# A change to a kernel

A Trainium2 kernel in Tile for eight cores. Each change is traced through the code before it is run; then its result is given, and at the end why.

## The inputs

From the reference program:

~~~python
kernel_name = 'mk_xattn_ffn_d2_seqx_r8_1f18a5'
~~~

The reference program's inputs, by name, type and shape, before any split over the cores:

~~~text
x: bfloat16 [8, 128, 128]
ctx_768: bfloat16 [8, 128, 96]
L0_xattn_Wq: bfloat16 [128, 128]
L0_xattn_bq: bfloat16 [128]
L0_xattn_Wkv: bfloat16 [256, 96]
L0_xattn_bkv: bfloat16 [256]
L0_xattn_Wo: bfloat16 [128, 128]
L0_xattn_bo: bfloat16 [128]
L0_ffn_router_w: bfloat16 [8, 128]
L0_ffn_expert_fc: bfloat16 [8, 128, 512]
L0_ffn_expert_proj: bfloat16 [8, 128, 512]
L1_xattn_Wq: bfloat16 [128, 128]
L1_xattn_bq: bfloat16 [128]
L1_xattn_Wk: bfloat16 [96, 128]
L1_xattn_bk: bfloat16 [128]
L1_xattn_Wv: bfloat16 [96, 128]
L1_xattn_bv: bfloat16 [128]
L1_xattn_Wo: bfloat16 [128, 128]
L1_xattn_bo: bfloat16 [128]
L1_ffn_Wg: bfloat16 [128, 8]
L1_ffn_bg: bfloat16 [8]
L1_ffn_W1: bfloat16 [8, 128, 256]
L1_ffn_b1: bfloat16 [8, 256]
L1_ffn_W2: bfloat16 [8, 256, 128]
L1_ffn_b2: bfloat16 [8, 128]
~~~

## The kernel

This version passes the check below.

~~~python
import math
import concourse.tile as tile
from concourse import bass, mybir
BF = mybir.dt.bfloat16
F32 = mybir.dt.float32
U32 = mybir.dt.uint32
ALU = mybir.AluOpType
ACT = mybir.ActivationFunctionType
AX = mybir.AxisListType
ENG = mybir.EngineType
WARM = True
def input_shard_spec():
    b = ("core_a", "core_b", "hbm")
    return {"x": (b, None, None), "ctx_768": (b, None, None)}
def kernel(tc, ins, outs):
    nc = tc.nc
    out = outs[0]
    pe, dve, act, pool = nc.tensor, nc.vector, nc.scalar, nc.gpsimd
    mm = pe.matmul
    with (
        tc.sbuf_pool(name="sb", bufs=1) as sb,
        tc.sbuf_pool(name="wk", bufs=2) as wk,
        tc.psum_pool(name="pbig", bufs=3) as pbig,
        tc.psum_pool(name="psm", bufs=2) as psm,
        tc.psum_pool(name="pacc", bufs=2) as pacc,
        tc.psum_pool(name="pdum", bufs=1) as pdum,
        tc.manual_schedule(engines={ENG.PE, ENG.DVE, ENG.Activation, ENG.Pool, ENG.SP}),
    ):
        def T(shape, dt, name):
            return sb.tile(shape, dt, name=name)
        def small(shape, dt, name):
            return psm.tile(shape, dt, name=name, tag="small")
        def bank(shape, name):
            return pbig.tile(shape, F32, name=name, tag="big")
        ident = T([128, 128], BF, "ident")
        ones = T([128, 512], BF, "ones")
        eps = T([128, 1], F32, "eps")
        iota8 = T([128, 8], F32, "iota8")
        v1 = [T([128, 16, 9], BF, f"v1_{i}") for i in range(2)]
        wkp = [T([96, 4, 136], BF, f"wkp{i}") for i in range(2)]
        bkp = [T([1, 4, 136], BF, f"bkp{i}") for i in range(2)]
        e8 = T([8, 8, 128], BF, "e8")
        xs = T([128, 128], BF, "xs")
        ctx = T([128, 96], BF, "ctx")
        wkv = T([128, 2, 96], BF, "wkv")
        wq0 = T([128, 128], BF, "wq0")
        wo0 = T([128, 128], BF, "wo0")
        rw = T([8, 128], BF, "rw")
        fc = T([128, 8, 512], BF, "fc")
        proj = T([128, 8, 512], BF, "proj")
        wq1 = T([128, 128], BF, "wq1")
        wk1 = T([96, 128], BF, "wk1")
        wv1 = T([96, 128], BF, "wv1")
        wo1 = T([128, 128], BF, "wo1")
        wg = T([128, 8], BF, "wg")
        w1 = T([128, 8, 256], BF, "w1")
        w2 = T([128, 8, 2, 128], BF, "w2")
        b1 = T([8, 256], BF, "b1")
        row = T([1, 2048 + 64], BF, "row")
        ROW = {}
        off = 0
        for n, w in (("L0_xattn_bkv", 256), ("L0_xattn_bq", 128), ("L0_xattn_bo", 128), ("L1_xattn_bk", 128), ("L1_xattn_bv", 128),
                     ("L1_xattn_bq", 128), ("L1_xattn_bo", 128), ("L1_ffn_bg", 8), ("L1_ffn_b2", 1024)):
            ROW[n] = row[0:1, off:off + w]
            off += w
        def ldrow(n):
            src = ins[n][:] if len(ins[n].shape) == 1 else ins[n][:].flatten()
            nc.sync.dma_start(out=ROW[n], in_=src.unsqueeze(0))
        nc.sync.dma_start(out=xs[:], in_=ins["x"][0])
        act.dma_start(out=ctx[:], in_=ins["ctx_768"][0])
        nc.sync.dma_start(out=wkv[:], in_=ins["L0_xattn_Wkv"].rearrange("(a p) c -> p a c", p=128))
        act.dma_start(out=wq0[:], in_=ins["L0_xattn_Wq"][:, :])
        act.preload_act_table_set("natural_log_exp_and_others")
        ldrow("L0_xattn_bkv")
        ldrow("L0_xattn_bq")
        nc.sync.dma_start(out=wo0[:], in_=ins["L0_xattn_Wo"][:, :])
        ldrow("L0_xattn_bo")
        nc.sync.dma_start(out=rw[:], in_=ins["L0_ffn_router_w"][:, :])
        nc.sync.dma_start(out=wk1[:], in_=ins["L1_xattn_Wk"][:, :])
        nc.sync.dma_start(out=wv1[:], in_=ins["L1_xattn_Wv"][:, :])
        ldrow("L1_xattn_bk")
        ldrow("L1_xattn_bv")
        nc.sync.dma_start(out=wq1[:], in_=ins["L1_xattn_Wq"][:, :])
        ldrow("L1_xattn_bq")
        ldrow("L1_xattn_bo")
        nc.sync.dma_start(out=wo1[:], in_=ins["L1_xattn_Wo"][:, :])
        nc.sync.dma_start(out=wg[:], in_=ins["L1_ffn_Wg"][:, :])
        ldrow("L1_ffn_bg")
        nc.sync.dma_start(out=b1[:], in_=ins["L1_ffn_b1"][:, :])
        ldrow("L1_ffn_b2")
        dve.memset(ones[:], 1.0)
        pool.memset(ident[:], 1.0)
        pool.affine_select(out=ident[:], in_=ident[:], compare_op=ALU.is_equal, fill=0.0, base=0,
                           pattern=[[-1, 128]], channel_multiplier=1)
        dve.memset(eps[:], 1e-5)
        for i in range(2):
            dve.memset(wkp[i][:], 0.0)
            dve.memset(bkp[i][:], 0.0)
            dve.memset(v1[i][:, :, 8:9], 1.0)
        for e in range(0, 8, 2):
            pool.dma_start(out=proj[:, e:e + 2], in_=ins["L0_ffn_expert_proj"][e:e + 2].rearrange("e d h -> d e h"))
        for e in range(0, 8, 2):
            pool.dma_start(out=fc[:, e:e + 2], in_=ins["L0_ffn_expert_fc"][e:e + 2].rearrange("e d h -> d e h"))
        def lhs_pad(t, v):
            f = t.rearrange("c v k -> c (v k)")
            return f[:, 128 * v:128 * v + 128]
        dum = pdum.tile([128, 512], F32, name="dum")
        def warm(n, w=128):
            if WARM:
                for _ in range(n):
                    mm(dum[:, 0:w], lhsT=ones[:, 0:128], rhs=ones[:, 0:w], start=True, stop=True)
        def transpose_ps(src, rows, cols, name="tp"):
            ps = small([cols, rows], BF, name)
            pe.transpose(ps[:], src, ident[:rows, :rows])
            return ps
        def copy(eng, out_, in_):
            if eng is act:
                act.copy(out=out_, in_=in_)
            else:
                eng.tensor_copy(out=out_, in_=in_)
        def transpose(src, rows, cols, name, eng=dve):
            ps = transpose_ps(src, rows, cols)
            dst = T([cols, rows], BF, name)
            copy(eng, dst[:], ps[:])
            return dst
        def stats(src):
            st = wk.tile([128, 6], F32, name="st", tag="st")
            dve.bn_stats(out=st[:], in_=src)
            mv = wk.tile([128, 2], F32, name="mv", tag="mv")
            dve.bn_aggr(out=mv[:], in_=st[:])
            lg = wk.tile([128, 1], F32, name="lg", tag="lg")
            act.activation(lg[:], mv[:, 1:2], ACT.Ln, bias=eps[:])
            rs = wk.tile([128, 1], F32, name="rs", tag="rs")
            act.activation(rs[:], lg[:], ACT.Exp, scale=-0.5)
            return mv, rs
        def normalize(src, mv, rs, name):
            xn = T([128, 128], BF, "xn" + name)
            dve.tensor_scalar(out=xn[:], in0=src, scalar1=mv[:, 0:1], scalar2=rs[:], op0=ALU.subtract, op1=ALU.mult)
            return transpose(xn[:], 128, 128, "xT" + name)
        def keys(i, bk):
            kps = bank([128, 4, 128], "kps")
            for v in range(4):
                mm(kps[:, v], lhsT=lhs_pad(wkp[i][:], v), rhs=ctxT[:], start=True, stop=False)
                mm(kps[:, v], lhsT=lhs_pad(bkp[i][:], v), rhs=ones[0:1, 0:128], start=False, stop=True)
            k = T([128, 4, 128], BF, f"kexp{i}")
            act.copy(out=k[:].rearrange("r v m -> r (v m)"), in_=kps[:].rearrange("r v m -> r (v m)"))
            return k
        def values(i, w, b, eng):
            vps = small([128, 16, 8], F32, "vps")
            mm(vps[:], lhsT=ctxT[:], rhs=w, start=True, stop=False)
            mm(vps[:], lhsT=ones[0:1, 0:128], rhs=b, start=False, stop=True)
            copy(eng, v1[i][:, :, 0:8], vps[:])
        warm(8, 512)
        mv, rs = stats(xs[:])
        ctxT = transpose(ctx[:], 128, 96, "ctxT", act)
        ps = small([96, 2, 128], BF, "tp2")
        for a in range(2):
            pe.transpose(ps[:, a], wkv[:, a], ident[:])
        wkvh = ps[:].rearrange("c a (h k j) -> c (a h) k j", h=8, k=2)
        def pad_dst(t):
            return t.rearrange("c v (q k) -> c v q k", k=8)[:, :, 0:16:4, :]
        act.copy(out=pad_dst(wkp[0][:]), in_=wkvh[:, :, 0, :].rearrange("c (p v) j -> c v p j", v=4))
        wv0 = T([96, 16, 8], BF, "wv0")
        act.copy(out=wv0[:], in_=wkvh[:, :, 1, :])
        bkv = ROW["L0_xattn_bkv"].rearrange("o (h k j) -> o h k j", h=16, k=2)
        pool.tensor_copy(out=pad_dst(bkp[0][:]), in_=bkv[:, :, 0, :].rearrange("o (p v) j -> o v p j", v=4))
        ps = transpose_ps(wq0[:], 128, 128)
        wq0T = T([128, 128], BF, "wq0T")
        xT = normalize(xs[:], mv, rs, "0")
        dve.tensor_copy(out=wq0T[:], in_=ps[:])
        kexp0 = keys(0, None)
        values(0, wv0[:].rearrange("c h j -> c (h j)"), bkv[:, :, 1, :], act)
        tasks = []
        def bg(n=1):
            for _ in range(min(n, len(tasks))):
                tasks.pop(0)()
        projT = T([128, 8, 4, 128], BF, "projT")
        def proj_task(e, eng):
            def f():
                p_ = small([128, 4, 128], BF, "tpp")
                for c in range(4):
                    pe.transpose(p_[:, c], proj[:, e, c * 128:(c + 1) * 128], ident[:])
                copy(eng, projT[:, e].rearrange("h c d -> h (c d)"), p_[:].rearrange("h c d -> h (c d)"))
            return f
        def attention(xT, wqT, bq, kexp, v, hook):
            qps = small([128, 128], F32, "qps")
            mm(qps[:], lhsT=bq, rhs=ones[0:1, 0:128], start=True, stop=False)
            mm(qps[:], lhsT=wqT, rhs=xT[:], start=False, stop=True)
            q = wk.tile([128, 128], BF, name="q", tag="q")
            dve.tensor_copy(out=q[:], in_=qps[:])
            O = pacc.tile([128, 16, 9], F32, name="O", tag="acc")
            def scores(p):
                S = bank([128, 4, 128], "S")
                r = slice(32 * p, 32 * p + 32)
                for i in range(4):
                    mm(S[:, i], lhsT=kexp[r, i, :], rhs=q[r, :], start=True, stop=True)
                return S
            S = [scores(0), scores(1)]
            PT = []
            for p in range(4):
                pt = wk.tile([128, 512], BF, name="PT", tag="PT", bufs=4)
                act.activation(pt[:], S[p][:].rearrange("k v q -> k (v q)"), ACT.Exp, scale=1.0 / math.sqrt(8.0))
                PT.append(pt)
                if p + 2 < 4:
                    S.append(scores(p + 2))
                hook(p)
                if p:
                    av(O, PT[p - 1], v, p - 1)
            av(O, PT[3], v, 3)
            rec = wk.tile([128, 16], F32, name="rec", tag="rec")
            dve.reciprocal(out=rec[:], in_=O[:, :, 8])
            On = wk.tile([128, 16, 8], BF, name="On", tag="On")
            dve.tensor_tensor(out=On[:], in0=O[:, :, 0:8], in1=rec[:].unsqueeze(2).to_broadcast([128, 16, 8]), op=ALU.mult)
            return On
        def av(O, pt, v, p):
            for i in range(4):
                mm(O[:, 4 * p + i, :], lhsT=pt[:, i * 128:(i + 1) * 128], rhs=v[:, 4 * p + i, :], start=True, stop=True)
        tasks += [proj_task(e, dve) for e in range(5)]
        wo0T = T([128, 128], BF, "wo0T")
        rwT = T([128, 8], BF, "rwT")
        def hook0(p):
            if p == 0:
                copy(dve, wo0T[:], transpose_ps(wo0[:], 128, 128)[:])
                copy(dve, rwT[:], transpose_ps(rw[:], 8, 128)[:])
            bg(1)
        On = attention(xT, wq0T[:], ROW["L0_xattn_bq"], kexp0, v1[0], hook0)
        x1 = pacc.tile([128, 128], F32, name="x1", tag="acc")
        mm(x1[:], lhsT=ident[:], rhs=xs[:], start=True, stop=False)
        mm(x1[:], lhsT=ones[0:1, 0:128], rhs=ROW["L0_xattn_bo"], start=False, stop=False)
        oT = transpose(On[:].rearrange("q h j -> q (h j)"), 128, 128, "oT0")
        mm(x1[:], lhsT=oT[:], rhs=wo0T[:], start=False, stop=True)
        bg(5)
        tasks += [proj_task(e, act) for e in range(5, 8)]
        bg(2)
        mv, rs = stats(x1[:])
        xT = normalize(x1[:], mv, rs, "1")
        acc = wk.tile([128, 128], F32, name="acc", tag="xacc", bufs=3)
        act.copy(out=acc[:], in_=x1[:])
        bg(1)
        lg0 = T([128, 8], F32, "lg0")
        m80 = T([128, 8], F32, "m80")
        i80 = T([128, 8], U32, "i80")
        oh = T([128, 8], F32, "oh")
        pool.iota(iota8[:], pattern=[[1, 8]], base=0, channel_multiplier=0, allow_small_or_imprecise_dtypes=True)
        def up0(e):
            h = bank([128, 4, 128], "h")
            for c in range(4):
                mm(h[:, c], lhsT=fc[:, e, c * 128:(c + 1) * 128], rhs=xT[:], start=True, stop=True)
            return h
        hs = {0: up0(0)}
        lps = small([128, 8], F32, "lps")
        mm(lps[:], lhsT=xT[:], rhs=rwT[:], start=True, stop=True)
        hs[1] = up0(1)
        dve.tensor_copy(out=lg0[:], in_=lps[:])
        dve.max(out=m80[:], in_=lg0[:])
        dve.max_index(out=i80[:], in_max=m80[:], in_values=lg0[:])
        i80f = T([128, 1], F32, "i80f")
        dve.tensor_copy(out=i80f[:], in_=i80[:, 0:1])
        sq = {}
        o2 = {}
        def act0(e):
            r = wk.tile([128, 512], BF, name="r", tag="r", bufs=4)
            act.activation(r[:], hs[e][:].rearrange("h c t -> h (c t)"), ACT.Relu)
            s = wk.tile([128, 512], BF, name="s", tag="s", bufs=4)
            (pool if e in (1, 3, 5) else dve).tensor_tensor(out=s[:], in0=r[:], in1=r[:], op=ALU.mult)
            sq[e] = s
        def down0(e):
            o2[e] = pacc.tile([128, 128], F32, name="o2", tag="acc")
            for c in range(4):
                mm(o2[e][:], lhsT=sq[e][:, c * 128:(c + 1) * 128], rhs=projT[:, e, c], start=c == 0, stop=c == 3)
        order = list(range(8))
        acc_ = [acc]
        def comb0(e):
            n = wk.tile([128, 128], F32, name="nacc", tag="xacc", bufs=3)
            dve.scalar_tensor_tensor(out=n[:], in0=o2[e][:], scalar=oh[:, e:e + 1], in1=acc_[0][:], op0=ALU.mult, op1=ALU.add)
            acc_[0] = n
        for e in range(8):
            act0(e)
            if e == 0:
                dve.tensor_scalar(out=oh[:], in0=iota8[:], scalar1=i80f[:], scalar2=None, op0=ALU.is_equal)
            if e + 2 < 8:
                hs[e + 2] = up0(e + 2)
            if e >= 1:
                down0(e - 1)
            if e >= 2:
                comb0(e - 2)
        down0(7)
        comb0(6)
        comb0(7)
        x2 = acc_[0]
        pool.tensor_copy(out=pad_dst(wkp[1][:]), in_=wk1[:].rearrange("c (p v j) -> c v p j", p=4, v=4))
        pool.tensor_copy(out=pad_dst(bkp[1][:]), in_=ROW["L1_xattn_bk"].rearrange("c (p v j) -> c v p j", p=4, v=4))
        pool.dma_start(out=w1[:], in_=ins["L1_ffn_W1"].rearrange("e d h -> d e h"))
        pool.dma_start(out=w2[:], in_=ins["L1_ffn_W2"].rearrange("e (h c) d -> h e c d", c=2))
        pool.tensor_copy(out=e8[:], in_=ident[0:8, 0:8].unsqueeze(2).to_broadcast([8, 8, 128]))
        values(1, wv1[:], ROW["L1_xattn_bv"], act)
        kexp1 = keys(1, None)
        mv, rs = stats(x2[:])
        xT = normalize(x2[:], mv, rs, "2")
        On = attention(xT, wq1[:], ROW["L1_xattn_bq"], kexp1, v1[1], lambda p: None)
        act.preload_act_table_set("natural_log_exp_and_others")
        y = pacc.tile([128, 128], F32, name="y", tag="acc")
        mm(y[:], lhsT=ones[0:1, 0:128], rhs=ROW["L1_xattn_bo"], start=True, stop=False)
        oT = transpose(On[:].rearrange("q h j -> q (h j)"), 128, 128, "oT1")
        mm(y[:], lhsT=oT[:], rhs=wo1[:], start=False, stop=True)
        x3 = T([128, 128], F32, "x3")
        dve.tensor_tensor(out=x3[:], in0=y[:], in1=x2[:], op=ALU.add)
        mv, rs = stats(x3[:])
        act.preload_act_table(ACT.Gelu)
        def bias1(k):
            h = bank([128, 2, 2, 128], "h1")
            for c in range(2):
                mm(h[:, c], lhsT=b1[:, c::2], rhs=e8[:, 2 * k:2 * k + 2, :], start=c == 0, stop=False, skip_group_check=True)
            return h
        hb = [bias1(0), bias1(1), bias1(2)]
        xT = normalize(x3[:], mv, rs, "3")
        def up1(k):
            for c in range(2):
                for j in range(2):
                    mm(hb[k][:, c, j], lhsT=w1[:, 2 * k + j, c::2], rhs=xT[:], start=False, stop=c == 1 and j == 1, skip_group_check=True)
        up1(0)
        lps = small([128, 8], F32, "lps")
        mm(lps[:], lhsT=xT[:], rhs=wg[:], start=True, stop=False)
        mm(lps[:], lhsT=ones[0:1, 0:128], rhs=ROW["L1_ffn_bg"], start=False, stop=True)
        up1(1)
        up1(2)
        m8 = T([128, 8], F32, "m81")
        i8 = T([128, 8], U32, "i81")
        lg1 = T([128, 8], F32, "lg1")
        nm = T([128, 1], F32, "nm")
        th = T([128, 8], F32, "th")
        dve.tensor_copy(out=lg1[:], in_=lps[:])
        dve.max(out=m8[:], in_=lg1[:])
        dve.tensor_scalar(out=nm[:], in0=m8[:, 0:1], scalar1=-0.1, scalar2=None, op0=ALU.mult)
        gl = {}
        def gelu(k):
            g_ = wk.tile([128, 2, 2, 128], BF, name="gl", tag="r", bufs=4)
            act.activation(g_[:].rearrange("h a b t -> h (a b t)"), hb[k][:].rearrange("h a b t -> h (a b t)"), ACT.Gelu)
            gl[k] = g_
        gelu(0)
        act.activation(th[:], lg1[:], ACT.Tanh, scale=0.1, bias=nm[:])
        dve.max_index(out=i8[:], in_max=m8[:], in_values=lg1[:])
        i8f = T([128, 2], F32, "i8f")
        dve.tensor_copy(out=i8f[:], in_=i8[:, 0:2])
        mk = T([128, 8], F32, "mk")
        mk2 = T([128, 8], F32, "mk2")
        dve.tensor_scalar(out=mk[:], in0=iota8[:], scalar1=i8f[:, 0:1], scalar2=None, op0=ALU.is_equal)
        dve.tensor_scalar(out=th[:], in0=th[:], scalar1=-1.0, scalar2=1.0, op0=ALU.mult, op1=ALU.add)
        dve.scalar_tensor_tensor(out=mk2[:], in0=iota8[:], scalar=i8f[:, 1:2], in1=mk[:], op0=ALU.is_equal, op1=ALU.add)
        ex = T([128, 8], F32, "ex")
        dve.reciprocal(out=ex[:], in_=th[:])
        dve.tensor_scalar(out=ex[:], in0=ex[:], scalar1=2.0, scalar2=-1.0, op0=ALU.mult, op1=ALU.add)
        ge = T([128, 8], F32, "ge")
        dve.tensor_tensor(out=ge[:], in0=ex[:], in1=mk2[:], op=ALU.mult)
        zz = T([128, 1], F32, "zz")
        sm = T([128, 1], F32, "sm")
        dn = T([128, 1], F32, "dn")
        acc_ = [None]
        dps = {}
        def down1(e):
            k, j = divmod(e, 2)
            o = pacc.tile([128, 128], F32, name="o2", tag="acc")
            mm(o[:], lhsT=ones[0:1, 0:128], rhs=ROW["L1_ffn_b2"][:, 128 * e:128 * e + 128], start=True, stop=False)
            for c in range(2):
                mm(o[:], lhsT=gl[k][:, c, j], rhs=w2[:, e, c], start=False, stop=c == 1)
            dps[e] = o
        def comb1(e):
            n = wk.tile([128, 128], F32, name="nacc", tag="xacc", bufs=3)
            if e:
                dve.scalar_tensor_tensor(out=n[:], in0=dps[e][:], scalar=ge[:, e:e + 1], in1=acc_[0][:], op0=ALU.mult, op1=ALU.add)
            else:
                dve.tensor_scalar(out=n[:], in0=dps[e][:], scalar1=ge[:, 0:1], scalar2=None, op0=ALU.mult)
            acc_[0] = n
        for k in range(4):
            if k:
                gelu(k)
            if k == 1:
                hb.append(bias1(3))
                up1(3)
            down1(2 * k)
            down1(2 * k + 1)
            comb1(2 * k)
            comb1(2 * k + 1)
            if k == 0:
                dve.tensor_reduce(out=zz[:], in_=ex[:], axis=AX.X, op=ALU.add)
                dve.tensor_reduce(out=sm[:], in_=ge[:], axis=AX.X, op=ALU.add)
                dve.scalar_tensor_tensor(out=dn[:], in0=zz[:], scalar=1e-9, in1=sm[:], op0=ALU.mult, op1=ALU.add)
                dve.reciprocal(out=dn[:], in_=dn[:])
        mine = T([128, 128], BF, "mine")
        dve.scalar_tensor_tensor(out=mine[:], in0=acc_[0][:], scalar=dn[:], in1=x3[:], op0=ALU.mult, op1=ALU.add)
        every = T([128, 8, 128], BF, "every")
        with tc.collective(replica_groups=[list(range(8))], shared_outs=[every[:]], sems=1) as cc:
            (recv,) = cc.sems
            cc.remote_dma_broadcast_einops(every[:], mine[:], remote_sem=recv, repeat="R p f -> S p R f")
            cc.wait_inc(recv, 16, acquire=[every[:]])
        nc.sync.dma_start(out=out.rearrange("b t d -> t b d"), in_=every[:])
~~~

## The check

Each version is built for the chip and then run in the instruction-level simulator with its race detector on. The run must end, and the outputs must be finite and agree with the reference within bounds. A version can fail by a data race, a semaphore race, a deadlock, NaN or inf, wrong values, a read of memory that it has not written, or a refusal by the build. The simulator fills memory that was never written with NaN and refuses most reads of bytes that still belong to an earlier tile. Tile gives a tile its slot at its first write; tiles of one tag take their slots in the order in which the code first writes them, while other ready work may be reordered; a deadlock over slots is found when the kernel is built.

## Change 1, to the kernel above

~~~diff
--- before.py
+++ after.py
@@ -69,9 +69,9 @@
         nc.sync.dma_start(out=xs[:], in_=ins["x"][0])
         act.dma_start(out=ctx[:], in_=ins["ctx_768"][0])
         nc.sync.dma_start(out=wkv[:], in_=ins["L0_xattn_Wkv"].rearrange("(a p) c -> p a c", p=128))
-        act.dma_start(out=wq0[:], in_=ins["L0_xattn_Wq"][:, :])
+        ldrow("L0_xattn_bkv")
+        nc.sync.dma_start(out=wq0[:], in_=ins["L0_xattn_Wq"][:, :])
         act.preload_act_table_set("natural_log_exp_and_others")
-        ldrow("L0_xattn_bkv")
         ldrow("L0_xattn_bq")
         nc.sync.dma_start(out=wo0[:], in_=ins["L0_xattn_Wo"][:, :])
         ldrow("L0_xattn_bo")
@@ -88,7 +88,8 @@
         ldrow("L1_ffn_bg")
         nc.sync.dma_start(out=b1[:], in_=ins["L1_ffn_b1"][:, :])
         ldrow("L1_ffn_b2")
-        dve.memset(ones[:], 1.0)
+        dve.memset(ones[:, 0:128], 1.0)
+        dve.memset(ones[:, 128:512], 1.0)
         pool.memset(ident[:], 1.0)
         pool.affine_select(out=ident[:], in_=ident[:], compare_op=ALU.is_equal, fill=0.0, base=0,
                            pattern=[[-1, 128]], channel_multiplier=1)
@@ -106,7 +107,7 @@
             return f[:, 128 * v:128 * v + 128]
         dum = pdum.tile([128, 512], F32, name="dum")
         def warm(n, w=128):
-            if WARM:
+            if WARM and n > 0:
                 for _ in range(n):
                     mm(dum[:, 0:w], lhsT=ones[:, 0:128], rhs=ones[:, 0:w], start=True, stop=True)
         def transpose_ps(src, rows, cols, name="tp"):
@@ -140,8 +141,9 @@
         def keys(i, bk):
             kps = bank([128, 4, 128], "kps")
             for v in range(4):
-                mm(kps[:, v], lhsT=lhs_pad(wkp[i][:], v), rhs=ctxT[:], start=True, stop=False)
-                mm(kps[:, v], lhsT=lhs_pad(bkp[i][:], v), rhs=ones[0:1, 0:128], start=False, stop=True)
+                mm(kps[:, v], lhsT=lhs_pad(wkp[i][:], v), rhs=ctxT[:], start=v == 0, stop=False, skip_group_check=True)
+            for v in range(4):
+                mm(kps[:, v], lhsT=lhs_pad(bkp[i][:], v), rhs=ones[0:1, 0:128], start=False, stop=v == 3, skip_group_check=True)
             k = T([128, 4, 128], BF, f"kexp{i}")
             act.copy(out=k[:].rearrange("r v m -> r (v m)"), in_=kps[:].rearrange("r v m -> r (v m)"))
             return k
@@ -150,9 +152,10 @@
             mm(vps[:], lhsT=ctxT[:], rhs=w, start=True, stop=False)
             mm(vps[:], lhsT=ones[0:1, 0:128], rhs=b, start=False, stop=True)
             copy(eng, v1[i][:, :, 0:8], vps[:])
-        warm(8, 512)
+        warm(21)
         mv, rs = stats(xs[:])
-        ctxT = transpose(ctx[:], 128, 96, "ctxT", act)
+        ctxT = transpose(ctx[:], 128, 96, "ctxT")
+        warm(1)
         ps = small([96, 2, 128], BF, "tp2")
         for a in range(2):
             pe.transpose(ps[:, a], wkv[:, a], ident[:])
@@ -163,12 +166,13 @@
         wv0 = T([96, 16, 8], BF, "wv0")
         act.copy(out=wv0[:], in_=wkvh[:, :, 1, :])
         bkv = ROW["L0_xattn_bkv"].rearrange("o (h k j) -> o h k j", h=16, k=2)
-        pool.tensor_copy(out=pad_dst(bkp[0][:]), in_=bkv[:, :, 0, :].rearrange("o (p v) j -> o v p j", v=4))
-        ps = transpose_ps(wq0[:], 128, 128)
-        wq0T = T([128, 128], BF, "wq0T")
+        warm(4)
         xT = normalize(xs[:], mv, rs, "0")
-        dve.tensor_copy(out=wq0T[:], in_=ps[:])
+        dve.tensor_copy(out=pad_dst(bkp[0][:]), in_=bkv[:, :, 0, :].rearrange("o (p v) j -> o v p j", v=4))
+        warm(1)
+        wq0T = transpose(wq0[:], 128, 128, "wq0T")
         kexp0 = keys(0, None)
+        warm(2)
         values(0, wv0[:].rearrange("c h j -> c (h j)"), bkv[:, :, 1, :], act)
         tasks = []
         def bg(n=1):
@@ -182,12 +186,13 @@
                     pe.transpose(p_[:, c], proj[:, e, c * 128:(c + 1) * 128], ident[:])
                 copy(eng, projT[:, e].rearrange("h c d -> h (c d)"), p_[:].rearrange("h c d -> h (c d)"))
             return f
-        def attention(xT, wqT, bq, kexp, v, hook):
+        def attention(xT, wqT, bq, kexp, v, hook, fill):
             qps = small([128, 128], F32, "qps")
-            mm(qps[:], lhsT=bq, rhs=ones[0:1, 0:128], start=True, stop=False)
-            mm(qps[:], lhsT=wqT, rhs=xT[:], start=False, stop=True)
+            mm(qps[:], lhsT=wqT, rhs=xT[:], start=True, stop=False)
+            mm(qps[:], lhsT=bq, rhs=ones[0:1, 0:128], start=False, stop=True)
             q = wk.tile([128, 128], BF, name="q", tag="q")
             dve.tensor_copy(out=q[:], in_=qps[:])
+            warm(3)
             O = pacc.tile([128, 16, 9], F32, name="O", tag="acc")
             def scores(p):
                 S = bank([128, 4, 128], "S")
@@ -195,15 +200,16 @@
                 for i in range(4):
                     mm(S[:, i], lhsT=kexp[r, i, :], rhs=q[r, :], start=True, stop=True)
                 return S
-            S = [scores(0), scores(1)]
+            S = [scores(0), scores(1), scores(2)]
             PT = []
             for p in range(4):
                 pt = wk.tile([128, 512], BF, name="PT", tag="PT", bufs=4)
                 act.activation(pt[:], S[p][:].rearrange("k v q -> k (v q)"), ACT.Exp, scale=1.0 / math.sqrt(8.0))
                 PT.append(pt)
-                if p + 2 < 4:
-                    S.append(scores(p + 2))
+                if p == 1:
+                    S.append(scores(3))
                 hook(p)
+                warm(fill[p])
                 if p:
                     av(O, PT[p - 1], v, p - 1)
             av(O, PT[3], v, 3)
@@ -223,38 +229,42 @@
                 copy(dve, wo0T[:], transpose_ps(wo0[:], 128, 128)[:])
                 copy(dve, rwT[:], transpose_ps(rw[:], 8, 128)[:])
             bg(1)
-        On = attention(xT, wq0T[:], ROW["L0_xattn_bq"], kexp0, v1[0], hook0)
+        On = attention(xT, wq0T[:], ROW["L0_xattn_bq"], kexp0, v1[0], hook0, (0, 0, 0, 0))
         x1 = pacc.tile([128, 128], F32, name="x1", tag="acc")
         mm(x1[:], lhsT=ident[:], rhs=xs[:], start=True, stop=False)
         mm(x1[:], lhsT=ones[0:1, 0:128], rhs=ROW["L0_xattn_bo"], start=False, stop=False)
+        pool.tensor_copy(out=pad_dst(wkp[1][:]), in_=wk1[:].rearrange("c (p v j) -> c v p j", p=4, v=4))
+        pool.tensor_copy(out=pad_dst(bkp[1][:]), in_=ROW["L1_xattn_bk"].rearrange("c (p v j) -> c v p j", p=4, v=4))
+        pool.iota(iota8[:], pattern=[[1, 8]], base=0, channel_multiplier=0, allow_small_or_imprecise_dtypes=True)
+        kexp1 = keys(1, None)
         oT = transpose(On[:].rearrange("q h j -> q (h j)"), 128, 128, "oT0")
+        values(1, wv1[:], ROW["L1_xattn_bv"], act)
         mm(x1[:], lhsT=oT[:], rhs=wo0T[:], start=False, stop=True)
-        bg(5)
-        tasks += [proj_task(e, act) for e in range(5, 8)]
-        bg(2)
+        tasks.append(proj_task(5, act))
+        bg(1)
         mv, rs = stats(x1[:])
+        tasks += [proj_task(e, act) for e in (6, 7)]
+        bg(1)
+        warm(12)
         xT = normalize(x1[:], mv, rs, "1")
         acc = wk.tile([128, 128], F32, name="acc", tag="xacc", bufs=3)
         act.copy(out=acc[:], in_=x1[:])
-        bg(1)
-        lg0 = T([128, 8], F32, "lg0")
         m80 = T([128, 8], F32, "m80")
         i80 = T([128, 8], U32, "i80")
+        i80f = T([128, 1], F32, "i80f")
         oh = T([128, 8], F32, "oh")
-        pool.iota(iota8[:], pattern=[[1, 8]], base=0, channel_multiplier=0, allow_small_or_imprecise_dtypes=True)
         def up0(e):
             h = bank([128, 4, 128], "h")
             for c in range(4):
                 mm(h[:, c], lhsT=fc[:, e, c * 128:(c + 1) * 128], rhs=xT[:], start=True, stop=True)
             return h
-        hs = {0: up0(0)}
+        hs = {0: up0(0), 1: up0(1)}
         lps = small([128, 8], F32, "lps")
         mm(lps[:], lhsT=xT[:], rhs=rwT[:], start=True, stop=True)
-        hs[1] = up0(1)
-        dve.tensor_copy(out=lg0[:], in_=lps[:])
-        dve.max(out=m80[:], in_=lg0[:])
-        dve.max_index(out=i80[:], in_max=m80[:], in_values=lg0[:])
-        i80f = T([128, 1], F32, "i80f")
+        hs[2] = up0(2)
+        bg(1)
+        dve.max(out=m80[:], in_=lps[:])
+        dve.max_index(out=i80[:], in_max=m80[:], in_values=lps[:])
         dve.tensor_copy(out=i80f[:], in_=i80[:, 0:1])
         sq = {}
         o2 = {}
@@ -265,21 +275,21 @@
             (pool if e in (1, 3, 5) else dve).tensor_tensor(out=s[:], in0=r[:], in1=r[:], op=ALU.mult)
             sq[e] = s
         def down0(e):
-            o2[e] = pacc.tile([128, 128], F32, name="o2", tag="acc")
+            if e % 4 == 0:
+                o2[e // 4] = pacc.tile([128, 4, 128], F32, name="o2", tag="acc")
             for c in range(4):
-                mm(o2[e][:], lhsT=sq[e][:, c * 128:(c + 1) * 128], rhs=projT[:, e, c], start=c == 0, stop=c == 3)
-        order = list(range(8))
+                mm(o2[e // 4][:, e % 4], lhsT=sq[e][:, c * 128:(c + 1) * 128], rhs=projT[:, e, c], start=c == 0, stop=c == 3)
         acc_ = [acc]
         def comb0(e):
             n = wk.tile([128, 128], F32, name="nacc", tag="xacc", bufs=3)
-            dve.scalar_tensor_tensor(out=n[:], in0=o2[e][:], scalar=oh[:, e:e + 1], in1=acc_[0][:], op0=ALU.mult, op1=ALU.add)
+            dve.scalar_tensor_tensor(out=n[:], in0=o2[e // 4][:, e % 4], scalar=oh[:, e:e + 1], in1=acc_[0][:], op0=ALU.mult, op1=ALU.add)
             acc_[0] = n
         for e in range(8):
             act0(e)
             if e == 0:
                 dve.tensor_scalar(out=oh[:], in0=iota8[:], scalar1=i80f[:], scalar2=None, op0=ALU.is_equal)
-            if e + 2 < 8:
-                hs[e + 2] = up0(e + 2)
+            if e + 3 < 8:
+                hs[e + 3] = up0(e + 3)
             if e >= 1:
                 down0(e - 1)
             if e >= 2:
@@ -288,32 +298,44 @@
         comb0(6)
         comb0(7)
         x2 = acc_[0]
-        pool.tensor_copy(out=pad_dst(wkp[1][:]), in_=wk1[:].rearrange("c (p v j) -> c v p j", p=4, v=4))
-        pool.tensor_copy(out=pad_dst(bkp[1][:]), in_=ROW["L1_xattn_bk"].rearrange("c (p v j) -> c v p j", p=4, v=4))
         pool.dma_start(out=w1[:], in_=ins["L1_ffn_W1"].rearrange("e d h -> d e h"))
         pool.dma_start(out=w2[:], in_=ins["L1_ffn_W2"].rearrange("e (h c) d -> h e c d", c=2))
         pool.tensor_copy(out=e8[:], in_=ident[0:8, 0:8].unsqueeze(2).to_broadcast([8, 8, 128]))
-        values(1, wv1[:], ROW["L1_xattn_bv"], act)
-        kexp1 = keys(1, None)
         mv, rs = stats(x2[:])
+        x2h = T([128, 128], BF, "x2h")
+        x2l = T([128, 128], BF, "x2l")
+        pool.tensor_copy(out=x2h[:], in_=x2[:])
+        pool.tensor_tensor(out=x2l[:], in0=x2[:], in1=x2h[:], op=ALU.subtract)
+        warm(22)
         xT = normalize(x2[:], mv, rs, "2")
-        On = attention(xT, wq1[:], ROW["L1_xattn_bq"], kexp1, v1[1], lambda p: None)
-        act.preload_act_table_set("natural_log_exp_and_others")
+        warm(2)
+        On = attention(xT, wq1[:], ROW["L1_xattn_bq"], kexp1, v1[1], lambda p: None, (6, 6, 6, 6))
         y = pacc.tile([128, 128], F32, name="y", tag="acc")
         mm(y[:], lhsT=ones[0:1, 0:128], rhs=ROW["L1_xattn_bo"], start=True, stop=False)
-        oT = transpose(On[:].rearrange("q h j -> q (h j)"), 128, 128, "oT1")
-        mm(y[:], lhsT=oT[:], rhs=wo1[:], start=False, stop=True)
-        x3 = T([128, 128], F32, "x3")
-        dve.tensor_tensor(out=x3[:], in0=y[:], in1=x2[:], op=ALU.add)
-        mv, rs = stats(x3[:])
-        act.preload_act_table(ACT.Gelu)
-        def bias1(k):
-            h = bank([128, 2, 2, 128], "h1")
+        mm(y[:], lhsT=ident[:], rhs=x2h[:], start=False, stop=False)
+        mm(y[:], lhsT=ident[:], rhs=x2l[:], start=False, stop=False)
+        def bias1(k, pl=None):
+            h = pl.tile([128, 2, 2, 128], F32, name="dum") if pl else bank([128, 2, 2, 128], "h1")
             for c in range(2):
                 mm(h[:, c], lhsT=b1[:, c::2], rhs=e8[:, 2 * k:2 * k + 2, :], start=c == 0, stop=False, skip_group_check=True)
             return h
-        hb = [bias1(0), bias1(1), bias1(2)]
-        xT = normalize(x3[:], mv, rs, "3")
+        def bias2(k):
+            o = pacc.tile([128, 4, 128], F32, name="o2", tag="acc")
+            mm(o[:], lhsT=ones[0:1, 0:128], rhs=ROW["L1_ffn_b2"][:, 512 * k:512 * k + 512], start=True, stop=False, skip_group_check=True)
+            return o
+        hb = [bias1(0)]
+        oT = transpose(On[:].rearrange("q h j -> q (h j)"), 128, 128, "oT1")
+        hb.append(bias1(1))
+        mm(y[:], lhsT=oT[:], rhs=wo1[:], start=False, stop=True)
+        mv, rs = stats(y[:])
+        act.preload_act_table(ACT.Gelu)
+        x3 = T([128, 128], F32, "x3")
+        hb.append(bias1(2))
+        o2 = [bias2(0)]
+        warm(8)
+        xT = normalize(y[:], mv, rs, "3")
+        act.copy(out=x3[:], in_=y[:])
+        hb.append(bias1(3, pdum))
         def up1(k):
             for c in range(2):
                 for j in range(2):
@@ -324,59 +346,55 @@
         mm(lps[:], lhsT=ones[0:1, 0:128], rhs=ROW["L1_ffn_bg"], start=False, stop=True)
         up1(1)
         up1(2)
+        up1(3)
+        o2.append(bias2(1))
         m8 = T([128, 8], F32, "m81")
         i8 = T([128, 8], U32, "i81")
+        i8f = T([128, 2], F32, "i8f")
         lg1 = T([128, 8], F32, "lg1")
         nm = T([128, 1], F32, "nm")
         th = T([128, 8], F32, "th")
-        dve.tensor_copy(out=lg1[:], in_=lps[:])
-        dve.max(out=m8[:], in_=lg1[:])
-        dve.tensor_scalar(out=nm[:], in0=m8[:, 0:1], scalar1=-0.1, scalar2=None, op0=ALU.mult)
+        mk = T([128, 8], F32, "mk")
+        mk2 = T([128, 8], F32, "mk2")
+        ex = T([128, 8], F32, "ex")
+        ge = T([128, 8], F32, "ge")
+        zz = T([128, 1], F32, "zz")
+        sm = T([128, 1], F32, "sm")
+        dn = T([128, 1], F32, "dn")
         gl = {}
         def gelu(k):
             g_ = wk.tile([128, 2, 2, 128], BF, name="gl", tag="r", bufs=4)
             act.activation(g_[:].rearrange("h a b t -> h (a b t)"), hb[k][:].rearrange("h a b t -> h (a b t)"), ACT.Gelu)
             gl[k] = g_
         gelu(0)
+        dve.tensor_copy(out=lg1[:], in_=lps[:])
+        dve.max(out=m8[:], in_=lg1[:])
+        dve.tensor_scalar(out=nm[:], in0=m8[:, 0:1], scalar1=-0.1, scalar2=None, op0=ALU.mult)
         act.activation(th[:], lg1[:], ACT.Tanh, scale=0.1, bias=nm[:])
         dve.max_index(out=i8[:], in_max=m8[:], in_values=lg1[:])
-        i8f = T([128, 2], F32, "i8f")
         dve.tensor_copy(out=i8f[:], in_=i8[:, 0:2])
-        mk = T([128, 8], F32, "mk")
-        mk2 = T([128, 8], F32, "mk2")
         dve.tensor_scalar(out=mk[:], in0=iota8[:], scalar1=i8f[:, 0:1], scalar2=None, op0=ALU.is_equal)
         dve.tensor_scalar(out=th[:], in0=th[:], scalar1=-1.0, scalar2=1.0, op0=ALU.mult, op1=ALU.add)
         dve.scalar_tensor_tensor(out=mk2[:], in0=iota8[:], scalar=i8f[:, 1:2], in1=mk[:], op0=ALU.is_equal, op1=ALU.add)
-        ex = T([128, 8], F32, "ex")
         dve.reciprocal(out=ex[:], in_=th[:])
         dve.tensor_scalar(out=ex[:], in0=ex[:], scalar1=2.0, scalar2=-1.0, op0=ALU.mult, op1=ALU.add)
-        ge = T([128, 8], F32, "ge")
         dve.tensor_tensor(out=ge[:], in0=ex[:], in1=mk2[:], op=ALU.mult)
-        zz = T([128, 1], F32, "zz")
-        sm = T([128, 1], F32, "sm")
-        dn = T([128, 1], F32, "dn")
         acc_ = [None]
-        dps = {}
         def down1(e):
             k, j = divmod(e, 2)
-            o = pacc.tile([128, 128], F32, name="o2", tag="acc")
-            mm(o[:], lhsT=ones[0:1, 0:128], rhs=ROW["L1_ffn_b2"][:, 128 * e:128 * e + 128], start=True, stop=False)
             for c in range(2):
-                mm(o[:], lhsT=gl[k][:, c, j], rhs=w2[:, e, c], start=False, stop=c == 1)
-            dps[e] = o
+                mm(o2[e // 4][:, e % 4], lhsT=gl[k][:, c, j], rhs=w2[:, e, c], start=False, stop=c == 1, skip_group_check=True)
         def comb1(e):
             n = wk.tile([128, 128], F32, name="nacc", tag="xacc", bufs=3)
+            o = o2[e // 4][:, e % 4]
             if e:
-                dve.scalar_tensor_tensor(out=n[:], in0=dps[e][:], scalar=ge[:, e:e + 1], in1=acc_[0][:], op0=ALU.mult, op1=ALU.add)
+                dve.scalar_tensor_tensor(out=n[:], in0=o, scalar=ge[:, e:e + 1], in1=acc_[0][:], op0=ALU.mult, op1=ALU.add)
             else:
-                dve.tensor_scalar(out=n[:], in0=dps[e][:], scalar1=ge[:, 0:1], scalar2=None, op0=ALU.mult)
+                dve.tensor_scalar(out=n[:], in0=o, scalar1=ge[:, 0:1], scalar2=None, op0=ALU.mult)
             acc_[0] = n
         for k in range(4):
             if k:
                 gelu(k)
-            if k == 1:
-                hb.append(bias1(3))
-                up1(3)
             down1(2 * k)
             down1(2 * k + 1)
             comb1(2 * k)
~~~

### Trace

1. The diff in order.
   - Loads: `wq0` and `bkv` move to the SP queue. The `ones` memset is split in two. `warm` gains `n > 0`.
   - `keys`: one `start` for the whole `kps` bank (tag `big`).
   - Opening: `warm(21)`; the `ctxT` copy moves to VectorE, as does the `bkp[0]` copy; `wq0T` goes through `transpose`.
   - `attention`: order of the `qps` pair, three `S` tiles up front, `fill`.
   - `wkp[1]`, `bkp[1]`, `iota8`, `keys(1)`, `values(1)` move up, before the layer-0 router. The `bg` calls and the `tasks` list are rearranged.
   - Router: `lg0` goes, and `max`/`max_index` read `lps` in PSUM. Three `up0` tiles up front.
   - `o2`: four experts per bank (tag `acc`).
   - `x2h`, `x2l` are new and the residual is added by matmul into `y`. `bias1(3, pdum)` and `bias2` are new. The `lg1` chain moves after `gelu(0)`; `down1` and `comb1` index `o2`.

2. Loads and `ones`. `ones[:, 0:128]` and `ones[:, 128:512]` together cover 512 columns. `warm(21)` reads only 0:128. `bkv` and `wq0` each have one DMA writer under the same name, emitted before their readers. Nothing is left unwritten here.

3. `keys`: could the single `start` lose a partial sum? v = 0 clears the `has_written` bits of its 2 KiB bank and writes columns 0-127. v = 1, 2, 3 find clear bits and overwrite columns 128-511. The second loop has `start=False` everywhere and adds the bias on set bits. The Trainium skill's PSUM page gives this idiom: `first_mm` only on the first matmul in a bank, with disjoint columns. The sums are right.

4. `attention` slots. `big` has three. `kps` uses one and `scores(0)`, `scores(1)` two more; `scores(2)` waits for ACT's copy of `kps`, already emitted. `scores(3)` is emitted at p = 1 after the Exp of S[0], whose slot frees it. S[0], S[1] and S[2] do not depend on S[3], so no cycle forms. At p = 3, `S[3]` exists in the list. `fill` has four entries, indexed 0 to 3. The `qps` pair still has one start and one stop.

5. Early layer-1 keys. `wkp[1]` and `bkp[1]` were zeroed by the memsets, and `v1[1][:, :, 8:9]` set to 1. The Pool copies precede `keys(1)`; operands are SBUF only, so Pool may do them. `iota8` is written before `oh` reads it. `kps` takes a `big` slot freed by an Exp.

6. The task list, counted by hand. `tasks += [proj_task(e, dve) for e in range(5)]` gives 0, 1, 2, 3, 4. `hook0` calls `bg(1)` for p = 0, 1, 2, 3 and pops 0, 1, 2, 3; only 4 remains.
   - After `x1`: `tasks.append(proj_task(5, act))` gives [4, 5]; `bg(1)` pops 4.
   - After `stats(x1[:])`: `tasks += [proj_task(e, act) for e in (6, 7)]` gives [5, 6, 7]; `bg(1)` pops 5.
   - The old `bg(1)` after `act.copy(out=acc[:], in_=x1[:])` is removed.
   - After `hs[2] = up0(2)`: `bg(1)` pops 6.
   The list still holds [7].

7. Is there a later `bg`? The expert loop contains `act0`, the `oh` line, `up0`, `down0`, `comb0`, and no `bg`. After it come `down0(7)`, `comb0(6)`, `comb0(7)`. The layer-1 attention receives `lambda p: None`, which pops nothing. So `proj_task(7, act)` is never called. As a cross-check, the earlier version popped 0-3 in the hooks, 4 in `bg(5)`, 5 and 6 in `bg(2)`, 7 in the last `bg(1)`: eight in all. The new version pops seven.

8. Does anything else write `projT[:, 7]`? The tile is allocated by `projT = T([128, 8, 4, 128], BF, "projT")`; no memset names it, and the only writer is `copy(eng, projT[:, e]...)` inside a task. `T` draws from pool `sb` with its own name, so no other tile fills it. `down0(7)` runs `mm(o2[1][:, 3], lhsT=sq[7]..., rhs=projT[:, 7, c])` for c = 0 to 3. It reads 4 x 128 columns on every partition that were never written. The one-hot does not shield it: `comb0(7)` multiplies the product by `oh[:, 7:8]` only after the matmul of `down0(7)` has read the slice.

9. Shared `o2` banks in layer 0. Experts 0-3 use bank 0 of the tile pair, 4-7 bank 1. Each group finishes its four matmuls before the next `start` in the bank; that clears bits, not data, so finished sums stay. Could VectorE's `comb0(0)` overlap `down0(2)` in one bank? Tile serializes same-bank pairs of two engines within a tensor. `comb0(0)` waits for `down0(1)`, emitted before it, and needs nothing from `down0(2)`, so no loop of waits arises.

10. Router from PSUM. `max` and `max_index` read `lps`, fp32. `max_index` takes `m80` from SBUF and one PSUM tensor, so the one-PSUM-input limit holds.

11. Residual through the PE. `x2h` and `x2l` are written by Pool from SBUF tiles before the matmuls into `y`. The one `start` is the bias matmul and the `stop` is on `oT`. A high and a low bf16 part keep about 16 bits, so precision is not the concern.

12. `pdum` and the layer-1 `o2`. The last `warm(8)` comes before `bias1(3, pdum)`, and no `warm` follows, so the one `dum` slot passes over without a cycle. `bias2(0)` takes the slot of `O`, whose reads precede `oT`. `bias2(1)` takes that of `y`, released by `normalize` and by the `x3` copy, both emitted before it; ACT reaches that copy ahead of `gelu(0)`. `bias2` writes 512 fp32 columns, one bank, with `start=True`, and `down1` adds with `start=False`.

13. Weighing. The other places close: slots, accumulation bits, operand memories and ordering. The stranded task is certain on every schedule, since it is fixed by Python list counts while tracing. The first fault expected is the read by `down0(7)` of the unwritten quarter-bank source `projT[:, 7]`. NaN in `x2` would be the downstream sign of the same fault, so E is the nearby alternative, but the cause met first is the unwritten read. The forecast is a failure by that read.

Verdict before the run: it reads memory that it has not written, or goes out of bounds (chance of passing: 3 in 100).

### Result

The version read memory that it had not written, or went out of bounds.

~~~text
concourse.bass_interp.WorkerFailure: Worker process crashed during simulation: 1 (exit code 1), 2 (exit code 1), 3 (exit code 1), 4 (exit code 1), 5 (exit code 1), 6 (exit code 1), 7 (exit code 1), 8 (exit code 1)
Worker 1 raised RuntimeError: Attempt to read data for sbuf tensor projT_257 (id: 44) accessed memory that's uninitialized
(The other workers' errors are in this exception's `raised`, and on stderr.)
~~~

## Trying a fix

Steps 6 to 8 found it. The message's `projT_257` is the tile `projT`, whose quarter `projT[:, 7]` keeps no writer because `proj_task(7, act)` stays in `tasks`. The repair is one more pop before `down0(7)`, without taking over the slot of a live `lps`.

~~~diff
--- before.py
+++ after.py
@@ -245,5 +245,5 @@
         mv, rs = stats(x1[:])
         tasks += [proj_task(e, act) for e in (6, 7)]
-        bg(1)
+        bg(2)
         warm(12)
         xT = normalize(x1[:], mv, rs, "1")
~~~

The pops become 0 to 3 in the hooks, then 4, then 5 and 6, then 7 after `hs[2] = up0(2)`: eight in all, so every `projT[:, e]` has its copy before `down0(e)`. The added task takes a `small` slot whose previous reader is already emitted, and task 7 takes the slot beside `lps`, so no cycle is expected. What remains is a fault in the layer-1 part that the crash hid. Chance of passing: 91 in 100.

The patched version passed the check.

The pass confirms that the missing pop was the only fault this check met; nothing was run on a chip. The patch cures the fault and keeps the change whole. Task 6 now comes before `warm(12)` and the `acc` copy, so its place after `hs[2] = up0(2)` goes to task 7. The try's "quarter `projT[:, 7]`" is false: it is one of eight slices.

## Why change 1 failed

The rule comes from the code: a task's instructions are emitted only when `bg` pops it, and `projT[:, e]` has no other writer. Before the change, `bg(5)`, `bg(2)` and the last `bg(1)` emptied the list ahead of the expert loop.

The output on a chip would be wrong too (not run): for a token whose `oh[:, 7:8]` is 1, the expert term in `x2` would be computed from leftover SBUF bytes.

The trace in hindsight. The forecast was right. Steps 6 and 7 decided it, with the recount of both versions, and step 8 found the sole writer and the reader.

Step 1 is false in saying that `bkv` moves to the SP queue: `ldrow` issued it with `nc.sync.dma_start` before the change too, so it only moves up in the code, and of the two only `wq0` changes queue. The slip does not touch the verdict.

Step 13 is false in "unwritten quarter-bank source `projT[:, 7]`": `projT` is an SBUF tile from `sb`, so no bank is involved, and the unwritten part is one of its eight expert slices, 4 x 128 bf16 values per partition. The quarter-bank is the matmul's output, `o2[1][:, 3]`.

The patched version keeps the changes of steps 3 to 5 and 9 to 12, so its pass settles those doubts for the simulator.

To carry over. When a change redistributes calls that drain a Python task list, count tasks appended against tasks popped up to the first read of each result, because a leftover task raises no error of its own.
